# A change to a kernel

A Trainium2 kernel in raw Bass. Each change is traced through the code before it is run; then its result is given, and at the end why.

## The inputs

From the reference program:

~~~python
kernel_name = 'mk_decoder_preln_d1_seqx_r8_0063a5'
~~~

The reference program's inputs, by name, type and shape:

~~~text
x: float32 [4, 256, 256]
ctx_2048: float32 [4, 1601, 256]
L0_attn_W_qkvz: float32 [256, 12288]
L0_attn_W_ba: float32 [256, 64]
L0_attn_conv_weight: float32 [8192, 4]
L0_attn_A_log: float32 [32]
L0_attn_dt_bias: float32 [32]
L0_attn_norm_weight: float32 [128]
L0_attn_W_out: float32 [4096, 256]
L0_xattn_Wq: float32 [256, 256]
L0_xattn_bq: float32 [256]
L0_xattn_Wkv: float32 [256, 512]
L0_xattn_bkv: float32 [512]
L0_xattn_Wp: float32 [256, 256]
L0_xattn_bp: float32 [256]
L0_ffn_w_gate: float32 [256, 1024]
L0_ffn_w_up: float32 [256, 1024]
L0_ffn_w_down: float32 [1024, 256]
~~~

## The kernel

This version passes the check below. Parts that the changes do not touch are left out, as marked.

~~~python
from contextlib import ExitStack
import numpy as np
import concourse.bass as bass
from concourse import mybir
ALU = mybir.AluOpType
ACT = mybir.ActivationFunctionType
F32 = mybir.dt.float32
BF16 = mybir.dt.bfloat16
F16 = mybir.dt.float16
I16 = mybir.dt.int16
AX_X = mybir.AxisListType.X
P = 128
B, S, D = 4, 256, 256
# ... lines 14 to 28 left out
C_IDENT = 0
# ... lines 30 to 33 left out
C_COLS = C_SUBEYE + SUB * SUB
def shape_constants():
# ... lines 36 to 38 left out
    out[:, C_IDENT:C_IDENT + P] = row == col
# ... lines 40 to 43 left out
    for i, level in enumerate(range(FIRST_LEVEL, LEVELS - 1)):
# ... lines 45 to 47 left out
def reach(engine, semaphore, count):
    if not isinstance(count, int) or count > 0:
        engine.wait_ge(semaphore, count)
def halves(ap, b):
    return ap.rearrange("p (j h r) -> p j h r", h=2, r=b)
def phase_norm_and_gates(nc, sem, x_sb, xnT, consts, G_all, B_all, EG_all, dram):
    with ExitStack() as ctx:
        def sb(name, shape, dt=F32):
            return ctx.enter_context(nc.sbuf_tensor(name, shape, dt))
# ... lines 57 to 75 left out
        def _(sp):
            sp.dma_start(x_sb[:], dram["x"].rearrange("b (c p) d -> p (b c) d", p=P)).then_inc(x_in, 16)
            sp.dma_start(consts[:], dram["consts"]).then_inc(const_in, 16)
# ... lines 79 to 82 left out
        def _(dve):
# ... lines 84 to 133 left out
        def _(act):
            act.wait_ge(mv_ready, 1)
            nc.scalar.activation(std[:], mv[:, :, 1], ACT.Sqrt, bias=consts_eps(nc, EPS_LN)).then_inc(std_ready, 1)
            for i in range(4):
                act.wait_ge(tr_full, i + 1)
                nc.scalar.copy(xnT[:, :, 2 * P * i:2 * P * (i + 1)], tr[i][:]).then_inc(xnT_ready, 1)
# ... lines 140 to 150 left out
        def _(pe):
            pe.wait_ge(const_in, 16)
            for i in range(4):
                pe.wait_ge(xn_ready, i + 1)
                for k in range(KD):
                    for t in range(2):
                        last = nc.tensor.transpose(tr[i][:, k, t * P:(t + 1) * P],
                                                   xn[:, 2 * i + t, k * P:(k + 1) * P], consts[:, 0:P])
# ... lines 159 to 167 left out
            nc.tensor.matmul(eg_ps[:], consts[:, C_LE:C_LE + P], G_all[:], start=True, stop=True).then_inc(eg_full, 1)
# ... lines 169 to 181 left out
    before = m * (len(ROUND_USES) // 2) - (len(ROUND_USES) - len(STAGED)) // 2 if not isinstance(m, int) or m else 0
    return u % 2, before + u // 2 + 1
def phase_delta_rule(nc, sem, x_sb, xnT, consts, G_all, B_all, EG_all, lane_dram, dram):
    with ExitStack() as ctx:
        def sb(name, shape, dt=F32):
            return ctx.enter_context(nc.sbuf_tensor(name, shape, dt))
        NG = NC * HV
        ident = consts[:, C_IDENT:C_IDENT + P]
# ... lines 190 to 214 left out
        E = [[sb(f"E{i}_{g}", [P, B, P]) for g in range(NG)] for i in range(2)]
# ... lines 216 to 222 left out
        last_e = [[sb(f"last_e{i}_{h}", [P, B]) for h in range(HV)] for i in range(2)]
# ... lines 224 to 231 left out
        bank = [ctx.enter_context(nc.psum_tensor(f"bank{g}", [P, 512], F32)) for g in range(NG)]
# ... lines 233 to 282 left out
        def per_b(ap, c, h=None):
            col = ap[:, c, :] if h is None else ap[:, h, c, :]
# ... lines 285 to 300 left out
        def _(sp):
# ... lines 302 to 308 left out
            def load_wo(m, par, wait):
                if wait:
                    reach(sp, out_full, (m - 1) * NG)
                sp.dma_start(wo[par][:], wout[:, bass.ds(m * HV, HV), :]).then_inc(wo_in[par], 16)
            def lanes(m, par):
# ... lines 314 to 324 left out
                reach(sp, w0_in, 16 * BLOCKS * m)
# ... lines 326 to 347 left out
        def _(pe):
            def fill(m, name):
                b, count = use(m, name)
                reach(pe, pj_free[b], count - 1)
# ... lines 352 to 393 left out
            def segment_sums(m, g):
                ps, full = fill(m, f"E{g}")
                pe.wait_ge(gm_ready, m * NG + g + 1)
                for b in range(B):
                    last = nc.tensor.matmul(v3(ps)[:, b, :], gm[g][:, b, :], consts[:, C_LE:C_LE + P],
                                            start=True, stop=True)
                last.then_inc(full, 1)
            def first_t(n, g):
                pe.wait_ge(w0_in, 16 * BLOCKS * (n + 1))
                reach(pe, yT_ready[g], n)
# ... lines 404 to 421 left out
            def turn_t(n, g, level):
                if level == FIRST_LEVEL + 1 and g == 0:
                    reach(pe, out_free, n * NG)
# ... lines 425 to 466 left out
            def from_state(n, par, g, side):
                h = g % HV
                if side is kT:
# ... lines 470 to 481 left out
            def project_out(n, j, par, c, h):
                if c == 0 and h == 0:
                    pe.wait_ge(wo_in[par], 16 * (j + 1))
                reach(pe, out_free, n * NG + c * HV + h)
# ... lines 486 to 596 left out
        def _(act):
# ... lines 598 to 601 left out
            def keep_raw(m, par, tile, hf, first=False):
# ... lines 603 to 607 left out
                if hf == 0:
                    if tile >= 2:
                        act.wait_ge(conv_step, 12 * m + 3 * (tile - 1))
                    elif not first:
                        act.wait_ge(conv_step, 12 * (m - 1) + 3 * (tile + 3))
                    if not first and tile < 2:
# ... lines 614 to 616 left out
                    if not first and tile >= 2:
                        b, count = use(m - 1, f"vt{tile - 2}1")
                        act.wait_ge(pj_full[b], count)
                nc.scalar.copy(raw[tile % 2][:, 2 * hf:2 * hf + 2, TAPS - 1:], ps)
                nc.scalar.activation(conv[tile][:, 2 * hf:2 * hf + 2, :], ps, ACT.Copy,
                                     scale=cw[par][:, tile, TAPS - 1:TAPS]).then_inc(free, 1)
            def gate_z(n, i):
# ... lines 624 to 626 left out
                if i % 2 == 0:
                    reach(act, y_ready[c * HV + HV - 1], n)
# ... lines 629 to 635 left out
            def keep_w(n, g, level):
# ... lines 637 to 639 left out
                nc.scalar.copy(odd, src).then_inc(wt_ready, 1)
            def keep(m, name, c, dst):
                ps, free = full(m, f"{name}{c}")
                nc.scalar.copy(dst[:, c], v3(ps)).then_inc(free, 1)
            def sum_squares(m, par, name, c):
# ... lines 645 to 647 left out
                if name == "kt" and c == 0:
                    nc.scalar.copy(Kt[par][:], ps)
# ... lines 650 to 656 left out
            def squares(n, par, g):
                act.wait_ge(o_ready[g], n + 1)
                reach(act, ss_ready[(g - 1) % NG], n + 1 if g else n)
# ... lines 660 to 668 left out
            def decays(m, par, g):
                ps, free = full(m, f"E{g}")
                reach(act, y_ready[g], m - 1)
# ... lines 672 to 675 left out
            def keep_t(n, g):
                act.wait_ge(g_full[g], n * G_STEPS[g // HV] + T0_STEP)
                nc.scalar.copy(T[g][:], v3(bank[g])).then_inc(t0_ready, 1)
# ... lines 679 to 760 left out
        def _(dve):
# ... lines 762 to 764 left out
            def convolve(m, par, tile):
                kept(m, ("k1", "q1", "v01", "v11")[tile])
                for i, tap in enumerate((2, 1, 0)):
# ... lines 768 to 793 left out
            def keep_x(n, g, level):
                dve.wait_ge(g_full[g], n * G_STEPS[g // HV] + X_STEP(level))
                if level < LEVELS - 1:
                    col = C_SIB + (level - FIRST_LEVEL) * HALF
                    mask = consts[:, col:col + HALF].unsqueeze(1).broadcast_to([P, B, HALF])
# ... lines 799 to 952 left out
        def _(pool):
# ... lines 954 to 957 left out
            def gates(m, par):
# ... lines 959 to 962 left out
                for g in range(NG):
                    nc.gpsimd.tensor_tensor(gm[g][:], consts[:, C_GT:C_GT + P].unsqueeze(1).broadcast_to([P, B, P]),
                                            per_b(gk, g // HV, g % HV), ALU.mult).then_inc(gm_ready, 1)
            def products(n, par, g):
# ... lines 967 to 972 left out
                reach(pool, yT_ready[g], n)
                if g == 0:
                    pool.wait_ge(conv_step, 12 * n + 12)
                nc.gpsimd.tensor_tensor(AT[g][:], E[par][g][:], consts[:, C_LE:C_LE + P].unsqueeze(1).broadcast_to([P, B, P]),
# ... lines 977 to 992 left out
            def invert(m):
                nc.gpsimd.tensor_copy(lane_w[:].rearrange("p s t -> p (s t)"),
                                      consts[:, C_SUBEYE:C_SUBEYE + SUB * SUB]).then_inc(lane_step, 1)
# ... lines 996 to 1037 left out
CTX = 1601
KEYS = B * CTX
FULL = KEYS // P
REST = KEYS - FULL * P
CH = FULL + 1
# ... lines 1043 to 1050 left out
class Norm:
# ... lines 1052 to 1077 left out
    def scalar(self, act, xnT):
# ... lines 1079 to 1081 left out
        for i in range(NT // 2):
            act.wait_ge(self.tr_full, i + 1)
            nc.scalar.copy(xnT[:, :, 2 * P * i:2 * P * (i + 1)], self.tr[i % 2][:]).then_inc(self.xnT_ready, 1)
# ... lines 1085 to 1095 left out
def phase_queries(nc, sem, x_sb, consts, Q3T, sq_all, dram):
    with ExitStack() as ctx:
        def sb(name, shape, dt=F32):
            return ctx.enter_context(nc.sbuf_tensor(name, shape, dt))
        norm = Norm(nc, ctx, sem, "ln2", x_sb, consts[:, C_IDENT:C_IDENT + P])
# ... lines 1101 to 1103 left out
        identb = sb("q_identb", [P, P], BF16)
# ... lines 1105 to 1113 left out
        def _(sp):
# ... lines 1115 to 1117 left out
        def _(dve):
            nc.vector.tensor_copy(identb[:], consts[:, C_IDENT:C_IDENT + P]).then_inc(identb_ready, 1)
# ... lines 1120 to 1142 left out
        def _(pe):
# ... lines 1144 to 1154 left out
            def turn(t):
                pe.wait_ge(qi_ready, t + 1)
                for half in range(2):
                    if t > 0:
                        pe.wait_ge(t_read, 2 * (t - 1) + half + 1)
                    for i in range(NH // 2):
                        h = half * (NH // 2) + i
                        last = nc.tensor.transpose(t_ps[half][0:KR, i, :],
                                                   qi[t % 2][:, h].rearrange("p a d -> p (a d)"), identb[:])
# ... lines 1164 to 1170 left out
        def _(act):
            norm.scalar(act, xnT)
            for t in range(NT):
                for half in range(2):
                    act.wait_ge(t_full, 2 * t + half + 1)
                    hs = slice(half * (NH // 2), (half + 1) * (NH // 2))
                    nc.scalar.copy(Q3T[:, hs, t * P:(t + 1) * P], t_ps[half][0:KR]).then_inc(t_read, 1)
def phase_keys_values(nc, sem, consts, Vq, sv_col, k_dram, dram):
    with ExitStack() as ctx:
        def sb(name, shape, dt=F32):
            return ctx.enter_context(nc.sbuf_tensor(name, shape, dt))
        ident = consts[:, C_IDENT:C_IDENT + P]
        identb = sb("kv_identb", [P, P], BF16)
# ... lines 1184 to 1192 left out
        Vf = sb("Vf", [P, CH, D])
# ... lines 1194 to 1223 left out
        def _(sp):
# ... lines 1225 to 1245 left out
            sp.dma_start(cx[1][0:REST, 0, :], ctx_rows[FULL * P:KEYS, :]).then_inc(cx_in[1], 16)
# ... lines 1247 to 1249 left out
            sp.dma_start(k_rows[:, :, FULL * P:KEYS], kT[1][:, :, 0:REST]).then_inc(k_out[1], 16)
# ... lines 1251 to 1253 left out
        def _(pe):
            pe.wait_ge(identb_ready, 1)
            def turn(i, j, par, c, rows=P):
                if c == 0:
                    pe.wait_ge(cx_in[par], 16 * (j + 1))
                reach(pe, cxT_ready[c], i)
# ... lines 1260 to 1263 left out
            def project(i, c, rows=P):
                pe.wait_ge(cxT_ready[c], i + 1)
                reach(pe, v_ready, PAIR * i - PAIR + c + 1)
# ... lines 1267 to 1270 left out
            def turn_keys(i, par, before, rows=None):
                for half in range(2):
                    reach(pe, kT_read, 2 * i)
                    for c in range(PAIR if rows is None else 1):
                        if half == 0 and c == 0:
                            pe.wait_ge(k_step[par], Q_STEPS * (before + 1))
                        n = P if rows is None else rows
                        for a in range(NH // 4):
                            pair = half * (NH // 4) + a
                            src = k3[0:n, c, 2 * pair:2 * pair + 2].rearrange("p h a d -> p (h a d)")
                            last = nc.tensor.transpose(kT_ps[half][0:2 * KR, a, c * P:c * P + n], src,
                                                       identb[0:n, 0:n])
# ... lines 1283 to 1308 left out
        def _(act):
            def keep_turned(i, c, rows=P):
                act.wait_ge(cx_full[c], i + 1)
                reach(act, kv_full[c], i)
                nc.scalar.copy(cxT[c][:, :, 0:rows], cx_ps[c][:, 0:KD, 0:rows]).then_inc(cxT_ready[c], 1)
            def parts(i, par, before, rows=P, n=PAIR):
                for part, step in enumerate((8, 10)):
                    act.wait_ge(k_step[par], Q_STEPS * before + step)
                    if part == 0:
                        reach(act, kT_full, 2 * i)
                    nc.scalar.copy(k3[0:rows, 0:n, :, part, :], k[par][0:rows, 0:n]).then_inc(k_step[par], 1)
            def keep_keys(i, par, stored, n=PAIR * P):
                for half in range(2):
                    act.wait_ge(kT_full, 2 * i + half + 1)
                    if half == 0:
                        reach(act, k_out[par], 16 * stored)
                    a = slice(half * (NH // 4), (half + 1) * (NH // 4))
                    nc.scalar.copy(kT[par][:, a, 0:n], kT_ps[half][0:2 * KR, :, 0:n]).then_inc(kT_read, 1)
# ... lines 1327 to 1343 left out
            nc.scalar.copy(sv_col[:], sv_ps[:, :, 0]).then_inc(sv_done, 1)
        @block.vector
        def _(dve):
            nc.vector.tensor_copy(identb[:], ident).then_inc(identb_ready, 1)
            nc.vector.memset(Vq[:, :, FULL, :], 0.0)
            dve.wait_ge(w_in, 32)
            def heads(ap):
                return ap.rearrange("p (h d) -> p h d", h=NH)
            def values(i, c, par, before, rows=P, only=False):
                dve.wait_ge(kv_full[c], i + 1)
                reach(dve, k_step[par], Q_STEPS * before)
                nc.vector.tensor_tensor(k[par][0:rows, c], heads(kv_ps[c][0:rows, 0:D]), heads(bkv[0:rows, 0:D]),
                                        ALU.add).then_inc(k_step[par], 2 if only else 1)
                vslot = Vf[0:rows, FULL, :] if rows < P else Vf[:, bass.ds(i * PAIR + c, 1), :].rearrange("p a d -> p (a d)")
                nc.vector.tensor_tensor(vslot, kv_ps[c][0:rows, D:2 * D], bkv[0:rows, D:2 * D],
                                        ALU.add).then_inc(v_ready, 1)
            def quantise(i, par, before, rows=P, n=PAIR):
                done = k_step[par]
                def at(step):
                    dve.wait_ge(done, Q_STEPS * before + step)
                kk, a, s = k[par][0:rows, 0:n], am[0:rows, 0:n], sk[0:rows, 0:n]
                def wide(t):
                    return t.unsqueeze(3).broadcast_to([rows, n, NH, HD])
                at(2)
                nc.vector.tensor_reduce(a, kk, AX_X, ALU.max, apply_absolute_value=True).then_inc(done, 1)
                at(3)
                nc.vector.tensor_scalar(s, a, 1.0 / 127.0, 1e-8, ALU.mult, ALU.max).then_inc(done, 1)
                at(4)
                nc.vector.reciprocal(a, s).then_inc(done, 1)
                at(5)
                nc.vector.tensor_tensor(kk, kk, wide(a), ALU.mult).then_inc(done, 1)
                at(6)
                nc.vector.tensor_scalar(kk, kk, ROUND, ROUND, ALU.add, ALU.subtract).then_inc(done, 1)
                at(7)
                nc.vector.tensor_tensor(kk, kk, wide(s), ALU.mult).then_inc(done, 1)
            def body(i, j, par):
                for c in range(PAIR):
                    values(i, c, 1 - par, j + par)
                quantise(i, 1 - par, j + par)
            for c in range(PAIR):
                values(0, c, 0, 0)
            quantise(0, 0, 0)
            each_step(dve, body)
            values(STEPS, 0, 1, STEPS // 2, REST, True)
            quantise(STEPS, 1, STEPS // 2, REST, 1)
            dve.wait_ge(v_ready, CH)
            nc.vector.tensor_reduce(vmax[:], Vf[:, 0:FULL, :].rearrange("p c d -> p d c"), AX_X, ALU.max,
                                    apply_absolute_value=True).then_inc(v_seen, 1)
            nc.vector.tensor_reduce(vrest[0:REST], Vf[0:REST, FULL:CH, :].rearrange("p c d -> p d c"), AX_X, ALU.max,
                                    apply_absolute_value=True).then_inc(v_seen, 1)
            dve.wait_ge(v_seen, 2)
            nc.vector.tensor_tensor(vmax[0:REST], vmax[0:REST], vrest[0:REST], ALU.max).then_inc(v_seen, 1)
            dve.wait_ge(vred, 1)
            nc.vector.tensor_scalar(sv[:], amv[:], 1.0 / 127.0, 1e-8, ALU.mult, ALU.max).then_inc(vred, 1)
            dve.wait_ge(vred, 2)
            nc.vector.reciprocal(rsv[:], sv[:]).then_inc(vq_step, 1)
            dve.wait_ge(vq_step, 1)
            for r, c0, c1 in ((slice(0, P), 0, FULL), (slice(0, REST), FULL, CH)):
                last = nc.vector.tensor_tensor(Vf[r, c0:c1, :], Vf[r, c0:c1, :],
                                               rsv[r].unsqueeze(1).broadcast_to([r.stop, c1 - c0, D]), ALU.mult)
            last.then_inc(vq_step, 1)
            dve.wait_ge(vq_step, 2)
            for r, c0, c1 in ((slice(0, P), 0, FULL), (slice(0, REST), FULL, CH)):
                nc.vector.tensor_scalar(Vq[r].rearrange("p h c d -> p c h d")[:, c0:c1],
                                        Vf[r, c0:c1, :].rearrange("p c (h d) -> p c h d", h=NH),
                                        ROUND, ROUND, ALU.add, ALU.subtract)
        @block.gpsimd
        def _(pool):
            def rests(par, before, rows=P, n=PAIR):
                kk, done = k[par][0:rows, 0:n], k_step[par]
                pool.wait_ge(done, Q_STEPS * before + 9)
                nc.gpsimd.tensor_tensor(kk, kk, k3[0:rows, 0:n, :, 0, :], ALU.subtract).then_inc(done, 1)
                pool.wait_ge(done, Q_STEPS * before + 11)
                nc.gpsimd.tensor_tensor(k3[0:rows, 0:n, :, 2, :], kk, k3[0:rows, 0:n, :, 1, :],
                                        ALU.subtract).then_inc(done, 1)
            rests(0, 0)
            each_step(pool, lambda i, j, par: rests(1 - par, j + par))
            rests(1, STEPS // 2, REST, 1)
            pool.wait_ge(v_seen, 3)
            nc.gpsimd.partition_all_reduce(amv[:], vmax[:], P, bass.bass_isa.ReduceOp.max).then_inc(vred, 1)
BANK = 512
GA = BANK
GE = 2 * BANK
AGROUPS = (KEYS + GA - 1) // GA
GROUPS = (KEYS + GE - 1) // GE
# ... lines 1429 to 1436 stand in the diff
        def sb(name, shape, dt=F32):
            return ctx.enter_context(nc.sbuf_tensor(name, shape, dt))
        K = [sb(f"K{i}", [P, KEYS], BF16) for i in range(2)]
        V = [sb(f"V{i}", [P, CH, HD], BF16) for i in range(2)]
# ... lines 1441 to 1446 stand in the diff
        nmax = [sb(f"nmax{i}", [P, 1]) for i in range(2)]
        bias = [sb(f"bias{i}", [P, 1]) for i in range(2)]
        sums = [sb(f"sums{i}", [P, GROUPS]) for i in range(2)]
        total = sb("total", [P, NH, NT])
# ... lines 1451 to 1462 stand in the diff
        def parity(i):
            return i % 2
        def head(i):
            return i // NT % 2, i % NT
        def ga(k):
            return slice(k * GA, min((k + 1) * GA, KEYS))
        def ge(k):
            return slice(k * GE, min((k + 1) * GE, KEYS))
        def a_groups(k):
# ... lines 1472 to 1478 stand in the diff
            return j * (UNITS // 2) + i // 2
        def each_pair(engine, step, tail):
            def body(j, more, steps=UNITS * GROUPS):
                for s in range(steps):
                    step(j, s, *divmod(s, GROUPS), more)
            body(0, True)
            with engine.Fori(1, NH // 2 - 1) as j:
                body(j, True)
# ... lines 1487 to 1492 stand in the diff
        def _(sp):
            def load(hh, par):
                sp.dma_start(K[par][0:KR], k_heads[:, bass.ds(hh, 1), :].rearrange("r a k -> r (a k)")).then_inc(head_in[par], 16)
                sp.dma_start(Q[par][0:KR], Q3T[:, bass.ds(hh, 1), :].rearrange("r a k -> r (a k)")).then_inc(head_in[par], 16)
                sp.dma_start(V[par][:], Vq[:, bass.ds(hh, 1)].rearrange("p a c d -> p (a c) d")).then_inc(head_in[par], 16)
                sp.dma_start(sq[par][:], sq_all[:, bass.ds(hh, 1), :].rearrange("p a t -> p (a t)")).then_inc(head_in[par], 16)
            def turn(j, i, p):
                c0, c1 = piece_chunks(p)
                sp.wait_ge(e_read, at(j, GROUPS, i, PIECES[p][1]))
                reach(sp, pv_done, at(j, len(PIECES), i - 2, p + 1))
                sp.dma_start_transpose(pT[parity(i)][:, c0:c1, :],
                                       prob[parity(i)][:, c0 * P:c1 * P]).then_inc(turned[parity(i)][p], 16)
            def reload(j, hh, par):
                sp.wait_ge(pv_done, at(j, len(PIECES), NT * (par + 1), 0))
                load(hh, par)
            for i in range(2):
                sp.wait_ge(zeros_ready, i + 1)
                load(i, i)
            sp.wait_ge(const_ready, 1)
            for j in range(NH // 2):
                for i in range(UNITS):
                    for p in range(len(PIECES)):
                        turn(j, i, p)
                    if i == 0 and j > 0:
                        reload(j - 1, 2 * j + 1, 1)
                    if i == NT and j < NH // 2 - 1:
                        reload(j, 2 * j + 2, 0)
        @block.tensor
        def _(pe):
            def find(j, i, k):
                hp, t = head(i)
                if t == 0 and k == 0:
                    pe.wait_ge(head_in[hp], 64 * (j + 1 + i // UNITS))
                first = i % UNITS == 0 and k == 0
                reach(pe, a_read, at(j, AGROUPS, i, k if first else k - ARING + 1))
                nc.tensor.matmul(a_ps[(i % UNITS + k) % ARING][:, 0:ga(k).stop - ga(k).start], Q[hp][:, t * P:(t + 1) * P],
                                 K[hp][:, ga(k)], start=True, stop=True).then_inc(a_full, 1)
            def score(j, i, k):
                hp, t = head(i)
                reach(pe, e_read, at(j, GROUPS, i, k - 1))
                lo, hi = ge(k).start, ge(k).stop
                for s in range(lo, hi, BANK):
                    e = min(s + BANK, hi)
                    last = nc.tensor.matmul(e_ps[(i + k) % 2][:, s - lo:e - lo], Q[hp][:, t * P:(t + 1) * P],
                                            K[hp][:, s:e], start=True, stop=True)
                last.then_inc(e_full, 1)
# ... lines 1539 to 1566 stand in the diff
            act.wait_ge(const_ready, 1)
            def exponentials(j, i, k):
# ... lines 1569 to 1583 stand in the diff
                dve.wait_ge(a_full, at(j, AGROUPS, i, k + 1))
                nc.vector.tensor_reduce(gmax[parity(i)][:, k:k + 1], a_ps[(i % UNITS + k) % ARING][:, 0:ga(k).stop - ga(k).start],
                                        AX_X, ALU.max).then_inc(a_read, 1)
            def make_bias(j, i):
                hp, t = head(i)
                if t == 0:
                    dve.wait_ge(head_in[hp], 64 * (j + 1 + i // UNITS))
                dve.wait_ge(a_read, at(j, AGROUPS, i, AGROUPS))
                nc.vector.tensor_reduce(nmax[parity(i)][:], gmax[parity(i)][:], AX_X, ALU.max,
                                        negate=True).then_inc(max_ready, 1)
# ... lines 1594 to 1623 stand in the diff
            nc.vector.tensor_scalar(total[:], total[:], UNSCALE, None, ALU.mult).then_inc(recip_ready, 1)
            dve.wait_ge(recip_ready, 1)
            nc.vector.reciprocal(total[:], total[:]).then_inc(recip_ready, 1)
            dve.wait_ge(recip_ready, 2)
            dve.wait_ge(att_done, NH * NT)
            heads = att[:].rearrange("p t (h d) -> p h t d", h=NH)
            nc.vector.tensor_tensor(heads, heads, total[:].unsqueeze(3).broadcast_to([P, NH, NT, HD]), ALU.mult)
F = 1024
FC = F // P
FH = F // 512
GRP = 4
def phase_project_and_feed(nc, sem, x_sb, consts, att, sv_col, dram):
    with ExitStack() as ctx:
        def sb(name, shape, dt=F32):
            return ctx.enter_context(nc.sbuf_tensor(name, shape, dt))
        ident = consts[:, C_IDENT:C_IDENT + P]
        wp = sb("wp", [P, KD, D])
        bp = sb("bp", [P, D])
        attT = [sb(f"attT{i}", [P, KD, P]) for i in range(2)]
        wp_in, at_full, attT_ready = sem("wp_in"), sem("p_at_full"), sem("attT_ready")
        bp_added = sem("bp_added")
        y_full, y_step = sem("y_full"), sem("y_step")
        with ExitStack() as inner:
            at_ps = [inner.enter_context(nc.psum_tensor(f"at_ps{i}", [P, 2 * KD, P], F32)) for i in range(2)]
            y_ps = [inner.enter_context(nc.psum_tensor(f"y_ps{i}", [P, 2 * D], F32)) for i in range(2)]
            block = inner.enter_context(nc.Block())
            @block.sync
            def _(sp):
                sp.dma_start(wp[:], dram["Wp"].rearrange("(k p) n -> p k n", p=P)).then_inc(wp_in, 16)
                sp.dma_start(bp[:], dram["bp"].partition_broadcast(P)).then_inc(wp_in, 16)
            @block.tensor
            def _(pe):
                def turn(t):
                    if t >= 2:
                        pe.wait_ge(attT_ready, t - 1)
                    for k in range(KD):
                        last = nc.tensor.transpose(at_ps[t % 2][:, k, :], att[:, t, k * P:(k + 1) * P], ident)
                    last.then_inc(at_full, 1)
                def project(t):
                    pe.wait_ge(attT_ready, t + 1)
                    if t >= 2:
                        pe.wait_ge(y_step, t - 1)
                    for k in range(KD):
                        last = nc.tensor.matmul(y_ps[t % 2][:, 0:D], attT[t % 2][:, k, :], wp[:, k, :],
                                                start=(k == 0), stop=(k == KD - 1))
                    last.then_inc(y_full, 1)
                turn(0)
                pe.wait_ge(wp_in, 32)
                for t in range(NT):
                    if t + 1 < NT:
                        turn(t + 1)
                    project(t)
            @block.scalar
            def _(act):
                for t in range(NT):
                    act.wait_ge(at_full, t + 1)
                    if t >= 2:
                        act.wait_ge(y_full, t - 1)
                    for k in range(KD):
                        last = nc.scalar.activation(attT[t % 2][:, k, :], at_ps[t % 2][:, k, :], ACT.Copy,
                                                    scale=sv_col[:, k:k + 1])
                    last.then_inc(attT_ready, 1)
            @block.vector
            def _(dve):
                dve.wait_ge(wp_in, 32)
                for t in range(NT):
                    nc.vector.tensor_tensor(x_sb[:, t, :], x_sb[:, t, :], bp[:], ALU.add).then_inc(bp_added, 1)
                for t in range(NT):
                    dve.wait_ge(bp_added, t + 1)
                    dve.wait_ge(y_full, t + 1)
                    nc.vector.tensor_tensor(x_sb[:, t, :], x_sb[:, t, :], y_ps[t % 2][:, 0:D], ALU.add).then_inc(y_step, 1)
        xnT = sb("xn3T", [P, KD, TOK])
        wg, wu = sb("wg", [P, KD, F]), sb("wu", [P, KD, F])
        wd = sb("wd", [P, FC, D])
        wg_in, wu_in, wd_in, xnT_done = sem("wg_in"), sem("wu_in"), sem("wd_in"), sem("xn3T_done")
        with ExitStack() as inner:
            norm = Norm(nc, inner, sem, "ln3", x_sb, ident)
            block = inner.enter_context(nc.Block())
            @block.sync
            def _(sp):
# ... lines 1704 to 1707 left out
            def _(pe):
                norm.tensor(pe)
            @block.scalar
            def _(act):
                norm.scalar(act, xnT)
            @block.vector
            def _(dve):
# ... lines 1715 to 1734 left out
        def _(sp):
# ... lines 1736 to 1740 left out
        def _(pe):
# ... lines 1742 to 1777 left out
        def _(act):
# ... lines 1779 to 1789 left out
            def keep_turned(t):
                for half in range(2):
# ... lines 1792 to 1794 left out
                    nc.scalar.copy(hT[t % 2][:, half * (FC // 2):(half + 1) * (FC // 2), :], h_ps[half][:]).then_inc(hT_ready, 1)
# ... lines 1796 to 1803 left out
        def _(dve):
# ... lines 1805 to 1813 left out
            def choose(t):
# ... lines 1815 to 1834 left out
                for i, (least, op) in enumerate(((2.0, ALU.is_ge), (1.0, ALU.is_ge), (0.0, ALU.is_ge), (1.0, ALU.is_le))):
# ... lines 1836 to 1848 left out
def rest_of_layer(nc, sem, x_sb, consts, dram):
    with ExitStack() as ctx:
        def sb(name, shape, dt=F32):
            return ctx.enter_context(nc.sbuf_tensor(name, shape, dt))
        att = sb("att", [P, NT, D])
        sv_col = sb("sv_col", [P, KD])
        with ExitStack() as attn:
            Q3T = attn.enter_context(nc.sbuf_tensor("Q3T", [KR, NH, TOK], BF16))
            sq_all = attn.enter_context(nc.sbuf_tensor("sq_all", [P, NH, NT], F32))
            Vq = attn.enter_context(nc.sbuf_tensor("Vq", [P, NH, CH, HD], BF16))
            k_dram = nc.dram_tensor("k_parts", (NH * KR, KEYS), BF16, kind="Internal").ap()
            phase_keys_values(nc, sem, consts, Vq, sv_col, k_dram, dram)
            phase_queries(nc, sem, x_sb, consts, Q3T, sq_all, dram)
            phase_attention(nc, sem, consts, Q3T, sq_all, Vq, k_dram, att)
        phase_project_and_feed(nc, sem, x_sb, consts, att, sv_col, dram)
# ... lines 1864 to 1866 left out
SHORT = {"x": "x", "ctx_2048": "ctx", "L0_attn_W_qkvz": "W_qkvz", "L0_attn_W_ba": "W_ba", "L0_attn_conv_weight": "conv",
# ... lines 1868 to 1870 left out
         "L0_ffn_w_up": "w_up", "L0_ffn_w_down": "w_down", "consts": "consts"}
def layer(nc, dram):
    with ExitStack() as ctx:
        def sb(name, shape, dt=F32):
            return ctx.enter_context(nc.sbuf_tensor(name, shape, dt))
        x_sb = sb("x_sb", [P, NT, D])
        consts = sb("consts", [P, C_COLS])
        with ExitStack() as attn:
            taken = []
            def sem(name):
                taken.append(attn.enter_context(nc.semaphore(name)))
                return taken[-1]
            xnT = attn.enter_context(nc.sbuf_tensor("xnT", [P, KD, TOK], F32))
            G_all, B_all, EG_all = (attn.enter_context(nc.sbuf_tensor(n, [P, NV * NT], F32)) for n in ("G_all", "B_all", "EG_all"))
            phase_norm_and_gates(nc, sem, x_sb, xnT, consts, G_all, B_all, EG_all, dram)
            lane_dram = [nc.dram_tensor(name, (P, SUB * SUB), F32, kind="Internal").ap() for name in ("lane_n_dram", "lane_w_dram")]
            phase_delta_rule(nc, sem, x_sb, xnT, consts, G_all, B_all, EG_all, lane_dram, dram)
            with nc.Block() as block:
                @block.sync
                def _(sp):
                    for s in taken:
                        sp.sem_clear(s)
        def sem(name):
            return ctx.enter_context(nc.semaphore(name))
        rest_of_layer(nc, sem, x_sb, consts, dram)
# ... lines 1896 to 1908 left out
~~~

## The check

Each version is built for the chip and then run in the instruction-level simulator with its race detector on. The run must end, and the outputs must be finite and agree with the reference within bounds. A version can fail by a data race, a semaphore race, a deadlock, NaN or inf, wrong values, a read of memory that it has not written, or a refusal by the build. The simulator fills memory that was never written with NaN and refuses most reads of bytes that still belong to an earlier tile.

## Change 1, to the kernel above

~~~diff
--- before.py
+++ after.py
@@ -1429,8 +1429,13 @@
 PER_T = GE // P
 UNITS = 2 * NT
 ARING = 3
-PIECES = ((0, 2), (2, 4), (4, GROUPS))
-WEIGH_LAG = 6
+PIECES = ((0, 2), (2, 4), (4, GROUPS - 1))
+REST0 = PIECES[-1][1] * PER_T
+REST_LAG = 2
+KEEP_LAG = 1
+WEIGH_LAG = 8
+FIND_AHEAD = 1
+I32 = mybir.dt.int32
 UNSCALE = 2.0 ** -24
 def phase_attention(nc, sem, consts, Q3T, sq_all, Vq, k_dram, att):
     with ExitStack() as ctx:
@@ -1441,6 +1446,7 @@
         Q = [sb(f"Q{i}", [P, TOK], BF16) for i in range(2)]
         sq = [sb(f"a_sq{i}", [P, NT]) for i in range(2)]
         ln255 = sb("ln255", [P, 1])
+        identb = sb("a_identb", [P, P], BF16)
         prob = [sb(f"prob{i}", [P, CH * P], I16) for i in range(2)]
         pT = [sb(f"pT{i}", [P, CH, P], I16) for i in range(2)]
         gmax = [sb(f"gmax{i}", [P, AGROUPS]) for i in range(2)]
@@ -1451,12 +1457,14 @@
         a_ps = [ctx.enter_context(nc.psum_tensor(f"a_ps{i}", [P, GA], F32)) for i in range(ARING)]
         e_ps = [ctx.enter_context(nc.psum_tensor(f"e_ps{i}", [P, GE], F32)) for i in range(2)]
         o_ps = ctx.enter_context(nc.psum_tensor("o_ps", [P, 512], F32))
+        rest_ps = o_ps[:, 256:256 + (CH - REST0) * P // 2].bitcast(BF16).rearrange("p (c q) -> p c q", q=P)
         head_in = [sem(f"head_in{i}") for i in range(2)]
         const_ready, zeros_ready = sem("a_const_ready"), sem("a_zeros_ready")
         a_full, a_read = sem("a_full"), sem("a_read")
         e_full, e_read = sem("e_full"), sem("e_read")
         max_ready, bias_ready = sem("max_ready"), sem("bias_ready")
         turned = [[sem(f"turned{i}_{p}") for p in range(len(PIECES))] for i in range(2)]
+        rest_full, rest_read = sem("rest_full"), sem("rest_read")
         pv_done, sum_ready, att_done, recip_ready = sem("pv_done"), sem("sum_ready"), sem("att_done"), sem("recip_ready")
         block = ctx.enter_context(nc.Block())
         k_heads = k_dram.rearrange("(h r) k -> r h k", r=KR)
@@ -1472,7 +1480,7 @@
             return range(k * GE // GA, min((k + 1) * GE // GA, AGROUPS))
         def piece_chunks(p):
             first, end = PIECES[p]
-            return first * PER_T, min(end * PER_T, CH)
+            return first * PER_T, end * PER_T
         def at(j, per_unit, i, k):
             return j * (UNITS * per_unit) + per_unit * i + k
         def same_parity(j, i):
@@ -1487,6 +1495,9 @@
             body(NH // 2 - 1, False, UNITS * GROUPS + tail)
         def lagging(j, s, lag):
             return None if isinstance(j, int) and j == 0 and s < lag or s - lag >= UNITS * GROUPS else divmod(s - lag, GROUPS)
+        def found(s, more):
+            unit, group = divmod(s + GROUPS + FIND_AHEAD, GROUPS)
+            return (unit, group) if unit < UNITS or (more and s < UNITS * GROUPS) else (None, None)
         def piece_ending(k):
             return next((p for p, (_, end) in enumerate(PIECES) if end == k + 1), None)
         @block.sync
@@ -1539,28 +1550,46 @@
             def weigh(j, i, p):
                 hp, t = head(i)
                 pe.wait_ge(turned[parity(i)][p], 16 * (same_parity(j, i) + 1))
+                c0, c1 = piece_chunks(p)
                 if p == 0:
                     reach(pe, att_done, at(j, 1, i, 0))
-                for c in range(*piece_chunks(p)):
+                    pe.wait_ge(rest_read, at(j, 1, i, 1))
+                if p == len(PIECES) - 1:
+                    c1 = CH
+                for c in range(c0, c1):
                     keys = min(P, KEYS - c * P)
                     last = nc.tensor.matmul(o_ps[:, 0:HD], pT[parity(i)][0:keys, c, :].bitcast(F16),
                                             V[hp][0:keys, c, :], start=(c == 0), stop=(c == CH - 1))
                 last.then_inc(pv_done, 1)
+            def turn_rest(j, i):
+                pe.wait_ge(e_read, at(j, GROUPS, i, GROUPS))
+                reach(pe, att_done, at(j, 1, i, 0))
+                for c in range(REST0, CH):
+                    keys = min(P, KEYS - c * P)
+                    last = nc.tensor.transpose(rest_ps[0:keys, c - REST0, :],
+                                               prob[parity(i)][:, c * P:c * P + keys].bitcast(BF16), identb[:])
+                last.then_inc(rest_full, 1)
             pe.wait_ge(const_ready, 1)
             for k in range(AGROUPS):
                 find(0, 0, k)
+            for k in range(FIND_AHEAD):
+                for a in a_groups(k):
+                    find(0, 1, a)
             def step(j, s, i, k, more):
-                follows = i + 1 < UNITS or (more and i < UNITS)
                 if i < UNITS:
                     score(j, i, k)
-                if follows:
-                    find(j, i + 1, a_groups(k)[0])
+                turned_rest = lagging(j, s, REST_LAG)
+                if turned_rest and turned_rest[1] == GROUPS - 1:
+                    turn_rest(j, turned_rest[0])
+                unit, group = found(s, more)
+                if unit is not None:
+                    find(j, unit, a_groups(group)[0])
                 weighed = lagging(j, s, WEIGH_LAG)
                 if weighed and piece_ending(weighed[1]) is not None:
                     weigh(j, weighed[0], piece_ending(weighed[1]))
-                if follows:
-                    for a in a_groups(k)[1:]:
-                        find(j, i + 1, a)
+                if unit is not None:
+                    for a in a_groups(group)[1:]:
+                        find(j, unit, a)
             each_pair(pe, step, WEIGH_LAG)
         @block.scalar
         def _(act):
@@ -1569,15 +1598,28 @@
                 hp, t = head(i)
                 if k == 0:
                     act.wait_ge(bias_ready, at(j, 1, i, 1))
-                    reach(act, pv_done, at(j, len(PIECES), i - 1, 0))
+                    reach(act, sum_ready, at(j, 1, i - 1, 0))
+                for p, (first, _) in enumerate(PIECES):
+                    if k == first:
+                        reach(act, turned[parity(i)][p], 16 * same_parity(j, i))
                 act.wait_ge(e_full, at(j, GROUPS, i, k + 1))
                 nc.scalar.activation(prob[parity(i)][:, ge(k)], e_ps[(i + k) % 2][:, 0:ge(k).stop - ge(k).start],
                                      ACT.Exp, bias=bias[parity(i)][:, 0:1], scale=sq[hp][:, t:t + 1],
                                      accum_out=sums[parity(i)][:, k:k + 1]).then_inc(e_read, 1)
+            def keep_rest(j, i):
+                act.wait_ge(rest_full, at(j, 1, i, 1))
+                reach(act, pv_done, at(j, len(PIECES), i - 1, 0))
+                whole, keys = KEYS // P - REST0, KEYS % P
+                nc.scalar.copy(pT[parity(i)][:, REST0:REST0 + whole, :].bitcast(I32), rest_ps[:, 0:whole, :].bitcast(I32))
+                nc.scalar.copy(pT[parity(i)][0:keys, CH - 1, :].bitcast(I32),
+                               rest_ps[0:keys, whole, :].bitcast(I32)).then_inc(rest_read, 1)
             def step(j, s, i, k, more):
                 if i < UNITS:
                     exponentials(j, i, k)
-            each_pair(act, step, 0)
+                turned_rest = lagging(j, s, KEEP_LAG)
+                if turned_rest and turned_rest[1] == GROUPS - 1:
+                    keep_rest(j, turned_rest[0])
+            each_pair(act, step, KEEP_LAG)
         @block.vector
         def _(dve):
             def group_max(j, i, k):
@@ -1594,30 +1636,39 @@
                 dve.wait_ge(max_ready, at(j, 1, i, 1))
                 nc.vector.scalar_tensor_tensor(bias[parity(i)][:], nmax[parity(i)][:], sq[hp][:, t:t + 1], ln255[:],
                                                ALU.mult, ALU.add).then_inc(bias_ready, 1)
-            def finish(j, i):
+            def add_sums(j, i):
                 hp, t = head(i)
                 dve.wait_ge(e_read, at(j, GROUPS, i, GROUPS))
                 nc.vector.tensor_reduce(total[:, bass.ds(2 * j + i // NT, 1), t], sums[parity(i)][:], AX_X,
                                         ALU.add).then_inc(sum_ready, 1)
+            def finish(j, i):
+                hp, t = head(i)
                 dve.wait_ge(pv_done, at(j, len(PIECES), i, len(PIECES)))
                 nc.vector.tensor_copy(att[:, t, bass.ds((2 * j + i // NT) * HD, HD)], o_ps[:, 0:HD]).then_inc(att_done, 1)
             for i in range(2):
                 nc.vector.memset(Q[i][:], 0.0)
                 nc.vector.memset(K[i][:], 0.0).then_inc(zeros_ready, 1)
                 nc.vector.memset(prob[i][:, KEYS:CH * P], 0)
+            nc.vector.tensor_copy(identb[:], consts[:, C_IDENT:C_IDENT + P])
             nc.vector.memset(ln255[:], LN255).then_inc(const_ready, 1)
             for k in range(AGROUPS):
                 group_max(0, 0, k)
             make_bias(0, 0)
+            for k in range(FIND_AHEAD):
+                for a in a_groups(k):
+                    group_max(0, 1, a)
             def step(j, s, i, k, more):
-                follows = i + 1 < UNITS or (more and i < UNITS)
-                if follows:
-                    for a in a_groups(k):
-                        group_max(j, i + 1, a)
-                    if k == GROUPS - 1:
-                        make_bias(j, i + 1)
+                unit, group = found(s, more)
+                if unit is not None:
+                    for a in a_groups(group):
+                        group_max(j, unit, a)
+                    if group == GROUPS - 1:
+                        make_bias(j, unit)
+                summed = lagging(j, s, REST_LAG)
+                if summed and summed[1] == GROUPS - 1:
+                    add_sums(j, summed[0])
                 weighed = lagging(j, s, WEIGH_LAG)
-                if weighed and weighed[1] == GROUPS - 1:
+                if weighed and piece_ending(weighed[1]) == len(PIECES) - 1:
                     finish(j, weighed[0])
             each_pair(dve, step, WEIGH_LAG)
             dve.wait_ge(sum_ready, NH * NT)
~~~

### Trace

1. The diff in order.
- Constants: `PIECES` becomes (0,2),(2,4),(4,6). `REST0` = 48, `WEIGH_LAG` 8, `REST_LAG` 2, `KEEP_LAG` 1, `FIND_AHEAD` 1.
- Memory: new SBUF `identb`; `rest_ps` aliases `o_ps` columns 256 onward. New semaphores `rest_full` and `rest_read`.
- `piece_chunks` loses its clamp, and `found` gives the unit and group of the lookahead.
- PE: `weigh` waits `rest_read` and its last piece runs to `CH`. `turn_rest` is new, and finds move one group earlier.
- ACT: the `pv_done` wait before exponentials becomes `sum_ready` plus per-piece `turned` waits. `keep_rest` writes `pT`.
- DVE: `add_sums` splits from `finish`; `identb` is filled; lookahead maxima move.

2. Numbers. `KEYS` = 6404, `FULL` = 50, `REST` = 4, `CH` = 51, `AGROUPS` = 13, `GROUPS` = 7, `PER_T` = 8, `NT` = 8, `UNITS` = 16. The pieces cover chunks 0-16, 16-32, 32-48. The rest is chunks 48, 49 and 50 with 128, 128 and 4 keys. All of it lies in exponential group 6 (columns 6144-6403).

3. PSUM. `rest_ps` takes fp32 columns 256 to 448 of a 512-column tensor, 384 bf16 viewed as [P,3,128]. Banks are 3 + 4 + 1 = 8, unchanged. SBUF grows by 256 bytes per partition.

4. Does a transpose break the `o_ps` sum? The Trainium skill (PSUM page) states that a 2-byte transpose clears the bank's written bits. `turn_rest(i)` is at step 7i+8. `weigh(i)` pieces end at k = 1, 3, 5, so they are at 7i+9, 7i+11, 7i+13. `turn_rest(i+1)` is at 7i+15. No transpose falls inside a group, and c == 0 starts with `start=True`.

5. Bank conflicts on `o_ps`. `finish(i-1)` reads it on DVE, and `turn_rest(i)` waits `att_done` ≥ i. ACT reads `rest_ps` after `rest_full` ≥ i+1; the next PE write is `weigh(i,0)`, which waits `rest_read` ≥ i+1. `finish(i)` needs all three `pv_done` of unit i, which follow that read. All three engines are ordered.

6. What did the removed `pv_done` wait protect? `prob`, of parity i.
- Groups 0, 2, 4 now wait `turned[parity][p]` ≥ 16·(i//2), the DMA of unit i-2; groups 1, 3, 5 are in the same pieces.
- Group 6 is read by `turn_rest(i-2)`, and ACT has already waited its `rest_full` in `keep_rest(i-2)`.
- `sums` waits `sum_ready` ≥ i-1, so `add_sums(i-2)` has read it.

7. Can `make_bias(i)` overwrite `bias` while exponentials of unit i-2 read it? `make_bias(i)` runs when s+8 = 7i+6, so s = 7i-2. DVE ran `add_sums(i-2)` at 7i-6, which waits `e_read` for all seven groups of i-2. It closes. `gmax` and `nmax` stay on DVE, and `max_ready` is waited before `gmax` is reused.

8. `pT` writes. `keep_rest(i)` waits `pv_done` ≥ 3(i-1), so `weigh(i-2)` is over. The DMA writes chunks 0-47 only, ACT 48-50. PE reads chunk 50 in four rows, which the second copy writes. The first copy has no increment of its own; ACT is strict FIFO and the second copy's increment follows it.

9. Operand values. Is an int32 ACT copy exact, when ScalarE computes in fp32? `prob` holds integers scaled by `LN255`, whose name points to 255 as the maximum. A packed pair is at most 255·65536+255 = 16711935, below 2^24 = 16777216, hence exact. The defining line of `LN255` is left out. The bf16 transpose moves tiny patterns, some of them subnormal; the Trainium skill (PSUM page) says that transposes write the input dtype uncast. Matching bf16 types and I32 offsets at multiples of 4 bytes are legal. ACT writes SBUF, so the narrow PSUM write rule is not touched.

10. Lookahead. Before the loop, unit 0 and unit 1 group 0 are found. Step 0 gives `found` = (1,1). Step 104 gives (16,0), step 111 gives (17,0), and the next pair's step 0 gives (1,1), so nothing is repeated. In the last pair units ≥ 16 return None. DVE uses the same function.

11. A-ring. `find(0,1,0)` uses slot 1, last held by (0,10), and waits `a_read` ≥ 11. `find(j,16,0)` uses slot 0, last held by (15,12), and waits for all reads. `find(j,16,1)` uses slot 1, held by (15,10), and its wait includes that read. All are right.

12. Tails and pair starts. In the last pair PE and DVE run 120 steps: the last weigh piece is at 105+5+8 = 118, `turn_rest(15)` and `add_sums(15)` at 113. ACT runs 113 steps and `keep_rest(15)` is at 112. In a later pair, step 0 of `WEIGH_LAG` gives (-2,6), which ends no piece. Step 2 gives (-1,1), and the wait is 16·8j, matching unit 15 of the previous pair. `keep_rest(j,-1)` waits `rest_full` ≥ 16j.

13. Deadlock? ACT at 7i+7 waits for `turn_rest(i)` at PE 7i+8. Ahead of it, `score(i+1,1)` needs `e_read` ≥ 7(i+1), already given. `turn_rest` needs `finish(i-1)` at DVE 7i+6, which needs `weigh(i-1,2)` at PE 7i+6, which needs a DMA gated by older exponentials. DVE's second maximum at that step needs the find after this weigh, and that find needs only older reads. `weigh(i,0)` at PE 7i+9 needs ACT 7i+7. SP's reload at i = 8 waits PE step 62 after a turn needing ACT step 61, and exponentials of unit 9 need only DMAs of unit 7, already issued. There is no cycle.

14. Reloads. `reload` waits all `pv_done` of the old head. `weigh(i,0)` waits `rest_read(i)`, so every exponential reading `sq` is over, and all scores are earlier on PE. `turned` never has two DMAs in flight: SP waits `pv_done` of unit i-2 for that piece.

15. `identb` is copied on DVE ahead of the `ln255` memset that raises `const_ready`, and PE waits for that before its first transpose.

16. Weighing. No ordering fault appears. The riskiest new access is the int32 copy of packed pairs out of `o_ps`'s bank. It is closed for order by `pe.wait_ge(rest_read, at(j, 1, i, 1))` and for value by the bound of 255. What remains is the handling of subnormal bf16 in the transpose and the unseen constant. The forecast is a pass.

Verdict before the run: it passes the check (chance of passing: 82 in 100).

### Result

The version passed the check. It also gave the right result on a Trainium2 chip.

## Why change 1 passed

A near version failed with a data race:

~~~text
PsumBankConflict: PSUM bank conflict (core 0): PE WRITE(o_ps) and the earlier DVE READ(o_ps) both use PSUM bank 7, partitions 0-31, and nothing orders them: the earlier instruction is DVE instruction #2155 and engine PE is only synchronized with DVE instructions through #2152.
Prior Instruction I-17445 : DVE TensorCopy wait:S[pv_done]>=3 out=[dt.float32@att_set:[[2048, 128], [1, 16]]] in=[dt.float32@o_ps_set:[[512, 128], [1, 16]]]  update:S[att_done]++1
[cut]
~~~

From that version to this one:

~~~diff
--- before.py
+++ after.py
@@ -1564,5 +1564,5 @@
             def turn_rest(j, i):
                 pe.wait_ge(e_read, at(j, GROUPS, i, GROUPS))
-                reach(pe, att_done, at(j, 1, i - 1, 0))
+                reach(pe, att_done, at(j, 1, i, 0))
                 for c in range(REST0, CH):
                     keys = min(P, KEYS - c * P)
@@ -1599,4 +1599,5 @@
                 if k == 0:
                     act.wait_ge(bias_ready, at(j, 1, i, 1))
+                    reach(act, sum_ready, at(j, 1, i - 1, 0))
                 for p, (first, _) in enumerate(PIECES):
                     if k == first:
@@ -1636,9 +1637,11 @@
                 nc.vector.scalar_tensor_tensor(bias[parity(i)][:], nmax[parity(i)][:], sq[hp][:, t:t + 1], ln255[:],
                                                ALU.mult, ALU.add).then_inc(bias_ready, 1)
-            def finish(j, i):
+            def add_sums(j, i):
                 hp, t = head(i)
                 dve.wait_ge(e_read, at(j, GROUPS, i, GROUPS))
                 nc.vector.tensor_reduce(total[:, bass.ds(2 * j + i // NT, 1), t], sums[parity(i)][:], AX_X,
                                         ALU.add).then_inc(sum_ready, 1)
+            def finish(j, i):
+                hp, t = head(i)
                 dve.wait_ge(pv_done, at(j, len(PIECES), i, len(PIECES)))
                 nc.vector.tensor_copy(att[:, t, bass.ds((2 * j + i // NT) * HD, HD)], o_ps[:, 0:HD]).then_inc(att_done, 1)
@@ -1662,4 +1665,7 @@
                     if group == GROUPS - 1:
                         make_bias(j, unit)
+                summed = lagging(j, s, REST_LAG)
+                if summed and summed[1] == GROUPS - 1:
+                    add_sums(j, summed[0])
                 weighed = lagging(j, s, WEIGH_LAG)
                 if weighed and piece_ending(weighed[1]) == len(PIECES) - 1:
~~~

The tightest place is the bank of `o_ps`. The change puts `rest_ps` at columns 256 to 448 of that tensor, while `finish` reads columns 0 to 16 on DVE. The columns are disjoint, but the Trainium skill (the PSUM page) has software keep engines apart by bank and quadrant, not by address.

`turn_rest(j, i)` runs at PE step 7i+8, after `weigh(i-1, 2)` at 7i+6. Queue order on PE does not wait for the DVE copy of unit i-1. The line `reach(pe, att_done, at(j, 1, i, 0))` does: `att_done` ≥ i means that `finish(i-1)` has completed. `weigh` then waits for `rest_read`, so the ACT read of `rest_ps` is over before PE writes the bank again.

The near version waited for `at(j, 1, i - 1, 0)`, one unit too few. For i = 1 that is 0, which `reach` skips. The message names a DVE TensorCopy from `o_ps` under `S[pv_done]>=3`, which is `finish` of unit 0, and says that PE is synchronized only through DVE #2152 while the copy is #2155. The PE write is not identified by number; it is likely the first transpose of `turn_rest(0, 1)`. The rule comes from the message and the skill page.

The passing version also gave the right result on the chip.

The trace in hindsight. The forecast was right. Step 5 decided it: `turn_rest(i)` waits for `att_done` ≥ i, exactly the bound that the near version lacks. Steps 4 and 12 recount correctly: transposes fall at 7i+8 and weighing at 7i+9, 7i+11 and 7i+13, so no transpose clears the written bits inside a group. Step 9 rested on the left-out definition of `LN255` and on an open doubt about subnormal bf16 patterns in the transpose; the simulator pass and the right result on the chip settle both for the tested inputs.

To carry over. When a change puts a second tile in the spare columns of a PSUM bank, check that each PE write into the bank waits for the last read of any column of it by another engine, and work out the wait count for the first units.
